# A change to a kernel

A Trainium2 kernel in raw Bass. Each change is traced through the code before it is run; then its result is given, and at the end why.

## The inputs

The reference program's inputs, by name, type and shape:

~~~text
L0_attn_x: float32 [1, 4096, 256]
L0_attn_ln_gamma: float32 [256]
L0_attn_ln_beta: float32 [256]
L0_attn_W_up: float32 [256, 256]
L0_attn_b_up: float32 [256]
L0_attn_conv_w: float32 [128, 1, 3]
L0_attn_conv_b: float32 [128]
L0_attn_W_delta: float32 [128, 128]
L0_attn_b_delta: float32 [128]
L0_attn_W_B: float32 [128, 64]
L0_attn_W_C: float32 [128, 64]
L0_attn_A_log: float32 [128, 64]
L0_attn_D: float32 [128]
L0_attn_W_down: float32 [128, 256]
L0_attn_b_down: float32 [256]
L0_ffn_gate: float32 [256, 8]
L0_ffn_experts_w1: float32 [8, 256, 1024]
L0_ffn_experts_w2: float32 [8, 1024, 256]
L0_ffn_experts_w3: float32 [8, 256, 1024]
~~~

## The kernel

This version passes the check below. Parts that the changes do not touch are left out, as marked.

~~~python
from contextlib import ExitStack
import numpy as np
import concourse.bass as bass
from concourse import mybir
P = 128
T, D, E, I, N = 4096, 256, 8, 1024, 64
NT = T // P
CH = 512
NC = T // CH
TC = CH // P
PAIRS = P // 2
QUADS = PAIRS // 4
PAIR_COUNT = NC * PAIRS
SLOT = P
FULL = 2 * T // SLOT
TILES = FULL + E - 1
KS = I // P
STEPS = KS // 2
SW = 2 * SLOT
WROW = 2 * 2 * P + D
BLOCKS = 2 * NT
BATCH = 4
BATCHES = BLOCKS // BATCH
TR = 4
H_RING, P_RING, B_RING, D_RING = 8, 8, 2, 4
EARLY_SETS, SETS = 3, 7
YH_RING = 6
EPS = 1e-5
# ... lines 29 to 35 stand in the diff
LOAD_OF = dict(step=4, out=2, rows=1, down=2, delta=2, b=2, c=2)
WORK_AFTER = dict(conv=("pairs", 10), add=("pairs", 12), tanh=("pairs", 15), sigmoid=("pairs", 17), silu=("pairs", 19),
                  right=("pairs", 20),
                  exp=("delta", 2), ln=("delta", 3),
# ... lines 40 to 81 left out
        for name, (kind, after) in WORK_AFTER.items():
# ... lines 83 to 87 left out
def mamba_and_experts(nc, x, gam, bet, w_up, b_up, conv_w, conv_b, w_dl, b_dl, w_b2, w_c2, a_log,
                      dvec, w_dn, b_dn, gate, w_all, c_ident, c_upper, c_pick, c_win, c_first,
                      c_start, c_token, out):
    with ExitStack() as ctx:
        def sb(name, shape, dt=F32):
            return ctx.enter_context(nc.sbuf_tensor(name, shape, dt))
        def sem(name):
            return ctx.enter_context(nc.semaphore(name))
        xn_d = nc.dram_tensor("xn_d", [T, D], F32).ap()
        results = nc.dram_tensor("results", [2 * T + TILES * P, D], F32).ap()
        delta_d = nc.dram_tensor("delta_d", [P, T], F32).ap()
        parts_d = nc.dram_tensor("parts_d", [2, P, T], F32).ap()
        xn = sb("xn", [P, NT, D])
# ... lines 101 to 110 left out
        a_neg = sb("a_neg", [P, PAIRS])
# ... lines 112 to 116 left out
        iota = sb("iota", [P, P])
        tiles = sb("tiles", [P, TILES])
# ... lines 119 to 142 left out
        ones, first, start, token = (hid[:, 3, a:b] for a, b in ((0, P), (P, P + E), (P + E, P + E + TILES),
# ... lines 144 to 149 left out
        def yh_row(c):
            return (YH_RING - 1 - c % YH_RING) * TC
        prob, slot_hi, slot_lo, goal = (route[:, 2 * k:2 * k + 2, :] for k in range(4))
        ring = arena[:, :].rearrange("p (r t) -> p r t", t=CH)
        colsT = (xgT[:, :, :, :].rearrange("p (x a) h t -> p x (a h t)", x=2), ring[:, 22:24, :])
        h_ring, p_ring = ring[:, 0:H_RING, :], ring[:, H_RING:H_RING + P_RING, :]
        b_ring = ring[:, H_RING + P_RING:H_RING + P_RING + B_RING, :]
# ... lines 157 to 163 stand in the diff
            return (xg, o_sb)[b % 2][:, :, :].rearrange("p s c -> p (s c)").rearrange("p (n c) -> p n c", c=P)
        def hots(b):
            home = ring[:, 8 + 2 * (b % 2):10 + 2 * (b % 2), :].rearrange("p a t -> p (a t)")
            return home[:, 0:BATCH * 2 * TILES].rearrange("p (n a h) -> p n a h", n=BATCH, a=2)
        def blocks(rep, b):
            return rep[:, b // (NT // BATCH), (b * BATCH) % NT:(b * BATCH) % NT + BATCH]
# ... lines 170 to 191 left out
        banks = [ctx.enter_context(nc.psum_tensor(f"bank{i}", [P, 512], F32)) for i in range(8)]
        a_bank, du_bank, y_bank = banks[0:2], banks[2:4], banks[4]
        gu_bank, o_bank = banks[5:7], banks[7]
        def last_bank(c, h):
            return banks[2 * (c % 2) + h]
        def bank_of(turn):
            return gu_bank[NUMBER[turn] % 2]
# ... lines 199 to 208 stand in the diff
        s_equal, s_val, s_hot, s_perm, s_placed = (sem(k) for k in ("s_equal", "s_val", "s_hot", "s_perm", "s_placed"))
        s_gatew, s_tapset = sem("s_gatew"), sem("s_tapset")
        s_cv, s_cvs, s_taps, s_first_sum, s_tanh, s_sig, s_u, s_sr = (sem(k) for k in ("s_cv", "s_cvs", "s_taps", "s_first_sum", "s_tanh", "s_sig", "s_u", "s_sr"))
        s_dp, s_bc, s_bcev, s_sp, s_dlt, s_hi = (sem(k) for k in ("s_dp", "s_bc", "s_bcev", "s_sp", "s_dlt", "s_hi"))
        s_partd = sem("s_partd")
        s_stack = [sem("s_stack0"), sem("s_stack1")]
        s_dl = [sem(f"s_dl{i}") for i in range(D_RING)]
        s_sel, s_exp, s_bm, s_scan = (sem(k) for k in ("s_sel", "s_exp", "s_bm", "s_scan"))
        s_carry, s_hc, s_red, s_gated = (sem(k) for k in ("s_carry", "s_hc", "s_red", "s_gated"))
        s_dn, s_add, s_bias = (sem(k) for k in ("s_dn", "s_add", "s_bias"))
        s_w = [sem(f"s_w{i}") for i in range(KS)]
        s_xg, s_tr = sem("s_xg"), sem("s_tr")
        s_gu, s_xgT, s_th, s_gt, s_ue, s_hid = (sem(k) for k in ("s_gu", "s_xgT", "s_th", "s_gt", "s_ue", "s_hid"))
        s_o, s_oev = sem("s_o"), sem("s_oev")
        s_res = sem("s_res")
        s_ld = [sem(f"s_ld{k}") for k in range(NC)]
        s_again = sem("s_again")
        s_st = [sem(f"s_st{k}") for k in range(4)]
        s_f, s_tf, s_mix, s_fin = (sem(k) for k in ("s_f", "s_tf", "s_mix", "s_fin"))
# ... lines 228 to 230 left out
        def ge(eng, s, n):
            if n > 0:
                eng.wait_ge(s, n)
        block = ctx.enter_context(nc.Block())
        @block.sync
        def _(sp):
            sp.dma_start(ident[:, :], c_ident).then_inc(s_first, 16)
            sp.dma_start(gsb[:, :, :], gate.rearrange("(h p) e -> p h e", p=P)).then_inc(s_first, 16)
            sp.dma_start(token[:, :], c_token).then_inc(s_first, 16)
            sp.dma_start(cpick, c_pick).then_inc(s_first, 16)
# ... lines 241 to 243 left out
            for dst, src in ((upper, c_upper), (win[:, :], c_win.rearrange("(c n) w -> n c w", c=2)),
# ... lines 245 to 247 left out
                             (a_neg[:, :], a_log.rearrange("(c n) k -> n c k", c=2)),
                             (vec[:, 0:2], gam), (vec[:, 2:4], bet), (vec[:, 4:6], b_up),
                             (vec[:, 6:9], conv_w), (vec[:, 9:10], conv_b), (vec[:, 10:11], b_dl),
# ... lines 251 to 257 stand in the diff
                sp.wait_ge(s_dlt, (c + 1) * KD)
                sp.dma_start(delta_d[:, cols(c)], stage("dlt")).then_inc(s_partd, 16)
                for n, name in enumerate(("hi", "lo")):
                    sp.dma_start(parts_d[n, :, cols(c)], stage(name)).then_inc(s_partd, 16)
            def load_stack(c):
                sp.wait_ge(s_partd, STORES * (c + 1))
# ... lines 264 to 268 left out
            def load_weights(i, steps):
# ... lines 270 to 278 left out
                with sp.Else():
                    for k in slots:
                        ge(sp, s_o, STEPS * (i - 1) + k // 2 + 1)
                        sp.sem_inc(s_w[k], 16)
# ... lines 283 to 289 left out
            sp.wait_ge(s_table, 1)
            sp.wait_ge(s_ytr, YH_RING)
            load_weights(0, (0, 1))
            sp.wait_ge(s_ytr, NC)
            load_weights(0, (2, 3))
            for s in range(PAIR_COUNT):
# ... lines 296 to 304 left out
                if s == RESULTS_AT:
                    sp.wait_ge(s_o, STEPS * TILES)
                    sp.wait_ge(s_res, 16 * TILES)
                    for c in range(EARLY_SETS):
                        load_results(c)
                if s == AGAIN_AT:
                    sp.wait_ge(s_bm, (NC - 1) * PAIRS)
                    sp.wait_ge(s_hc, (NC - 1) * PAIRS)
                    sp.wait_ge(s_partd, STORES * NC)
                    sp.wait_ge(s_red, QUADS * (NC - 1) + 1)
                if s >= AGAIN_AT and (s - AGAIN_AT) % 5 == 0 and s < AGAIN_AT + 5 * NC:
                    c = (s - AGAIN_AT) // 5
                    sp.dma_start(x_again[c], x[0, cols(c), :].rearrange("(n p) c -> p n c", p=P)).then_inc(s_again, 16)
            sp.wait_ge(s_gated, NC)
            sp.wait_ge(s_carry, NC * QUADS)
            for c in range(EARLY_SETS, SETS):
                load_results(c)
            for c in range(NC):
                sp.wait_ge(s_fin, 2 * c + 2)
                sp.dma_start(out[0, cols(c), :].rearrange("(n p) c -> p n c", p=P), out_rows(c)).then_inc(s_st[c % 4], 16)
                if c + SETS < NC:
                    load_results(c + SETS)
            for k in range(4):
# ... lines 328 to 340 stand in the diff
                                        bass.IndirectOffsetOnAxis(source[:, i:i + 1], 0)).then_inc(s_xg, 16)
            def state_by_c(s):
                c = s // PAIRS
                if s % PAIRS == 0:
                    pool.wait_ge(s_bcev, 2 * c + 2)
                if s == 0:
                    pool.wait_ge(s_perm, BATCHES)
                pool.wait_ge(s_scan, s + 1)
                ge(pool, s_red, (s - P_RING) // 4 + 1)
                pool.tensor_tensor(p_ring[:, s % P_RING, :], h_ring[:, s % H_RING, :], of_chunk(c_rep, c, 2),
                                   ALU.mult).then_inc(s_hc, 1)
            def bias_rows(c):
                pool.wait_ge(s_xst, 16 * 4)
                rows = xn[:, c * TC:(c + 1) * TC, 0:D]
                pool.tensor_tensor(rows, rows, bdn[:, :].unsqueeze(1).broadcast_to([P, TC, D]), ALU.add).then_inc(s_bias, 1)
            def hidden(i, j):
# ... lines 357 to 360 left out
                pool.tensor_tensor(hid[:, k % 4, :], gt[:, k % 2, :], ue[:, k % 2, :], ALU.mult).then_inc(s_hid, 1)
# ... lines 362 to 381 left out
            def silu_of_left(c):
# ... lines 383 to 385 left out
                pool.tensor_tensor(stage("u"), stage("thl"), stage("cv"), ALU.mult).then_inc(s_u, 1)
            def gate_of_right(c):
                pool.wait_ge(s_sig, 2 * c + 2)
                ge(pool, s_dn, 2 * (c - 1))
                pool.tensor_tensor(sr[:, c % 2, :], stage("thr"), b_rep[:, cols(c)], ALU.mult).then_inc(s_sr, 1)
            def delta_sum(c, part):
                base = KD * c
                if part == 0:
                    pool.wait_ge(s_sp, KS_P * c + 5)
                    pool.tensor_tensor(stage("dlt"), stage("dlt"), stage("ln"), ALU.add).then_inc(s_dlt, 1)
                elif part == 1:
                    pool.wait_ge(s_sp, KS_P * c + 6)
                    pool.tensor_tensor(stage("wm"), stage("wm"), stage("ex"), ALU.subtract).then_inc(s_dlt, 1)
                elif part == 2:
                    pool.wait_ge(s_dlt, base + 2)
                    pool.tensor_tensor(stage("dlt"), stage("dlt"), stage("wm"), ALU.subtract).then_inc(s_dlt, 1)
                else:
                    pool.wait_ge(s_dlt, base + 3)
                    pool.wait_ge(s_u, c + 1)
                    pool.tensor_tensor(stage("du"), stage("dlt"), stage("u"), ALU.mult).then_inc(s_dlt, 1)
            def low_part(c):
                pool.wait_ge(s_hi, c + 1)
# ... lines 408 to 420 stand in the diff
            for s in range(PAIR_COUNT):
                if s:
                    state_by_c(s - 1)
# ... lines 424 to 442 left out
            for c in range(NC):
                pool.wait_ge(s_ld[c], 32)
                pool.tensor_tensor(result_rows(c, 0), result_rows(c, 0), result_rows(c, 1), ALU.add).then_inc(s_f, 1)
        @block.scalar
        def _(act):
            def pick_columns(part):
                chosen = cpick.rearrange("p (a c) -> p a c", c=2).unsqueeze(2).broadcast_to([P, QUADS, N, 2])
                return act.activation(pick[:, part * QUADS:(part + 1) * QUADS, :].rearrange("p a (n c) -> p a n c", c=2),
                                      chosen, ACT.Identity, scale=mask[:, part:part + 1])
# ... lines 452 to 457 stand in the diff
                for h in range(2):
                    ins = act.activation(colsT[c % 2][:, h, :], banks[2 * (c % 2) + h][:, :], ACT.Copy)
                ins.then_inc(s_xev, 1)
            def evict_logits(c):
                act.wait_ge(s_logit, c + 1)
                ge(act, s_lback, c - 1)
                act.activation(logits_T[:, c % 2, :], (y_bank, o_bank)[c % 2][:, 0:P], ACT.Copy).then_inc(s_lcopy, 1)
            def make_taps():
                act.wait_ge(s_setup, 1)
                for tap in range(3):
                    act.activation(taps[:, tap, :], ident[:, :], ACT.Identity, scale=half[:, tap:tap + 1])
                act.activation(taps[:, 3, :], ident[:, :], ACT.Identity, scale=vec[:, 11:12]).then_inc(s_tapset, 1)
            act.wait_ge(s_first, 16 * FIRSTS)
            act.wait_ge(s_mask, 2)
            pick_columns(0)
            pick_columns(1).then_inc(s_pick, 1)
            roots = {0: 0, 1: 1, 3: 2, 5: 3}
# ... lines 475 to 480 stand in the diff
                evict_x(c)
                if c:
                    evict_logits(c - 1)
                if c == 5:
                    make_taps()
            def scale_rows(c):
                ge(act, s_ytr, c - YH_RING + 1)
                for n in range(c * TC, (c + 1) * TC):
                    ins = act.activation(yh[:, yh_row(c) + n % TC, :], xn[:, n, :], ACT.Identity, scale=rs2[:, n:n + 1])
                ins.then_inc(s_yh, 1)
            def evict_columns(c):
                act.wait_ge(s_ytr, c + 1)
                if c < 2:
                    act.wait_ge(s_logit, NC - 1 + c)
                ge(act, s_lr, c - 1)
                for h in range(2):
                    ins = act.activation(colsT[c % 2][:, h, :], banks[h][:, :], ACT.Identity,
                                         bias=vec[:, 2 + h:3 + h], scale=vec[:, h:h + 1])
                ins.then_inc(s_yev, 1)
            def evict_halves(c):
                left, right = half_banks(c)
                act.wait_ge(s_lr, c + 1)
                act.activation(c_rep[:, c, 2:CH + 2], left[:, :], ACT.Identity, bias=vec[:, 4:5])
                if c < NC - 1:
                    act.activation(c_rep[:, c + 1, 0:2], left[:, CH - 2:CH], ACT.Identity, bias=vec[:, 4:5])
                act.activation(b_rep[:, cols(c)], right[:, :], ACT.Identity, bias=half[:, 4:5], scale=0.5).then_inc(s_lrev, 1)
            def evict_conv(c):
                act.wait_ge(s_cv, c + 1)
                act.activation(stage("cv"), product_bank(c, "conv")[:, :], ACT.Identity, bias=half[:, 3:4]).then_inc(s_cvs, 1)
            def tap_product(c, part):
                if part == 0:
                    act.wait_ge(s_partd, STORES * c)
                    act.wait_ge(s_lrev, c + 1)
                tap = 2 - part
                act.activation(stage(("cv", "thl", "thr")[part]), of_chunk(c_rep, c, tap), ACT.Identity,
                               bias=0.0 if part else half[:, 3:4], scale=half[:, tap:tap + 1]).then_inc(s_taps, 1)
# ... lines 517 to 522 left out
            def sigmoids(c, part):
                act.wait_ge(s_tanh, 2 * c + 1 + part)
                name = ("thl", "thr")[part]
                act.activation(stage(name), stage(name), ACT.Identity, bias=1.0).then_inc(s_sig, 1)
            def softplus(c, part):
                if part == 0:
                    act.wait_ge(s_dp, c + 1)
                    act.activation(stage("ex"), product_bank(c, "delta")[:, :], ACT.Abs, bias=vec[:, 10:11]).then_inc(s_sp, 1)
                    act.activation(stage("dlt"), product_bank(c, "delta")[:, :], ACT.Relu, bias=vec[:, 10:11]).then_inc(s_sp, 1)
                elif part == 1:
                    act.wait_ge(s_sp, KS_P * c + 1)
                    act.activation(stage("ex"), stage("ex"), ACT.Exp, scale=-1.0).then_inc(s_sp, 1)
                elif part == 2:
                    act.wait_ge(s_sp, KS_P * c + 3)
                    act.activation(stage("wm"), stage("ex"), ACT.Identity, bias=1.0).then_inc(s_sp, 1)
                    act.activation(stage("ln"), stage("ex"), ACT.Ln, bias=1.0).then_inc(s_sp, 1)
                else:
                    act.wait_ge(s_sp, KS_P * c + 4)
                    act.activation(stage("wm"), stage("wm"), ACT.Identity, bias=-1.0).then_inc(s_sp, 1)
# ... lines 542 to 544 left out
            def evict_b(c):
                act.wait_ge(s_bc, 2 * c + 1)
                act.wait_ge(s_sr, c + 1)
                act.activation(b_rep[:, cols(c)], product_bank(c, "b")[:, :], ACT.Copy).then_inc(s_bcev, 1)
            def evict_c(c):
                act.wait_ge(s_bc, 2 * c + 2)
                act.activation(of_chunk(c_rep, c, 2), product_bank(c, "c")[:, :], ACT.Copy).then_inc(s_bcev, 1)
            def load_delta(s):
                c, ch = s // PAIRS, 32 * (s % 4) + 2 * ((s % PAIRS) // 4)
                if s % PAIRS == 0:
                    act.wait_ge(s_partd, STORES * (c + 1))
# ... lines 556 to 561 stand in the diff
                               ).then_inc(s_xgT, 1)
            def tanh_and_up(i, j):
                k, bank = STEPS * i + j, bank_of(("step", i, j))
                act.wait_ge(s_gu, k + 1)
                ge(act, s_gt, k)
                act.activation(th[:, :], bank[:, 0:SW], ACT.Tanh, scale=0.5).then_inc(s_th, 1)
                ge(act, s_hid, k - 1)
                act.activation(ue[:, k % 2, :], bank[:, SW:2 * SW], ACT.Copy).then_inc(s_ue, 1)
            def evict_out(i):
                act.wait_ge(s_o, STEPS * (i + 1))
                if i == 0:
                    act.wait_ge(s_placed, 5)
                ge(act, s_res, 16 * i)
                act.activation(o_sb[:, i % 2, :], o_bank[:, 0:D], ACT.Identity, scale=weight[:, i:i + 1]).then_inc(s_oev, 1)
            def save_carry(q):
                act.wait_ge(s_scan, 4 * q + 4)
# ... lines 578 to 596 left out
            act.wait_ge(s_stat, 40)
            scale_rows(0)
            evict_logits(NC - 1)
            scale_rows(1)
# ... lines 601 to 606 stand in the diff
            for part in range(2):
# ... lines 608 to 615 stand in the diff
            softplus(0, 0)
            softplus(0, 1)
            evict_b(0)
            softplus(0, 2)
            softplus(0, 3)
            evict_columns(3)
            evict_halves(2)
            evict_c(0)
            scale_rows(4)
            high_part(0)
# ... lines 626 to 648 stand in the diff
                    elif name == "tanh":
                        tanhs(c, r)
                    elif name == "sigmoid":
                        sigmoids(c, r)
                    elif name in ("exp", "ln", "less"):
                        softplus(c, 1 + ("exp", "ln", "less").index(name))
# ... lines 655 to 663 left out
            act.wait_ge(s_scan, PAIR_COUNT)
            for c in range(NC):
                act.wait_ge(s_f, c + 1)
                ge(act, s_fin, 2 * (c - 1))
                for h in range(2):
                    act.activation(last_bank(c, h)[:, :].rearrange("p (n c) -> p n c", c=D),
                                   half_rows(result_rows(c, 0), h), ACT.Tanh, scale=0.5).then_inc(s_tf, 1)
        @block.vector
        def _(v):
# ... lines 673 to 683 left out
            v.tensor_tensor(mask[:, :], quarter[:, 0:2], quarter[:, 2:4], ALU.add).then_inc(s_mask, 1)
            n_st = [0]
            def stat_step(ins):
                n_st[0] += 1
                ins.then_inc(s_stat, 1)
                v.wait_ge(s_stat, n_st[0])
# ... lines 690 to 695 left out
            for q in range(4):
                own = slice(8 * q, 8 * q + 8)
                v.wait_ge(s_x[q], 16)
                for n in range(8 * q, 8 * q + 8):
                    ins = v.bn_stats(stat[:, n, :], xn[:, n, :])
                stat_step(ins)
                for n in range(8 * q, 8 * q + 8):
                    ins = v.bn_aggr(mv[:, n, :], stat[:, n, :])
                stat_step(ins)
# ... lines 705 to 714 stand in the diff
                        v.tensor_copy(wbc[:, m, :].rearrange("p (n c) -> p n c", c=2), w_in[:, m, 0:N].unsqueeze(2).broadcast_to([P, N, 2]))
                    v.tensor_scalar(half[:, 0:3], vec[:, 6:9], 0.5, None, ALU.mult)
                    v.tensor_scalar(half[:, 3:4], vec[:, 9:10], 0.5, None, ALU.mult)
                    v.tensor_scalar(half[:, 4:5], vec[:, 5:6], 0.5, None, ALU.mult).then_inc(s_setup, 1)
            stat_step(v.tensor_tensor(ve2, mv[:, :, 1], rs, ALU.mult))
            stat_step(v.tensor_tensor(ve2, ve2, rs, ALU.mult))
            stat_step(v.tensor_scalar(ve2, ve2, EPS, None, ALU.add))
            v.wait_ge(s_root, 5)
            refine(rs2[:, :], root2, ve2)
            n_rt = [0]
            def link(ins):
                n_rt[0] += 1
                ins.then_inc(s_rt, 1)
                v.wait_ge(s_rt, n_rt[0])
# ... lines 729 to 734 left out
            m1, m2, den = small(2, NT), ring[:, 17, 32:64], ring[:, 17, 64:96]
            apart, ratio = small(3, NT), small(4, NT)
            descend = first[:, :].unsqueeze(1).broadcast_to([P, NT, E])
            for m in range(2):
                ins = v.tensor_copy(ne(lg)[:, 16 * m:16 * m + 16, :], gu_bank[m][:, :].rearrange("p (n k) -> p n k", k=32)[:, :, 0:E])
            link(ins)
            def one_hot(top, hot):
                link(v.tensor_reduce(top, ne(lg), AX.X, ALU.max))
                link(v.tensor_tensor(ne(cand), ne(lg), wide(top), ALU.is_equal))
                link(v.tensor_tensor(ne(cand), ne(cand), descend, ALU.mult))
                link(v.tensor_reduce(den, ne(cand), AX.X, ALU.max))
                link(v.tensor_tensor(ne(hot), ne(cand), wide(den), ALU.is_equal))
            one_hot(m1, hot1)
            link(v.scalar_tensor_tensor(out=lg, in0=hot1, scalar=-3.0e38, in1=lg, op0=ALU.mult, op1=ALU.add))
# ... lines 749 to 755 stand in the diff
            v.wait_ge(s_cnt, 2)
            v.wait_ge(s_ones, 1)
            link(v.tensor_tensor_scan(out=incl, data0=small(11), data1=y_bank[:, 256:512], initial=0.0,
                                      op0=ALU.mult, op1=ALU.add))
            link(v.tensor_tensor(excl, incl, y_bank[:, 256:512], ALU.subtract))
            link(v.tensor_tensor(cnt, iv[:, :, NT - 1], xv[:, :, 0], ALU.subtract))
            te = ring[:, 12:14, :].rearrange("p a t -> p (a t)")[:, 0:E * TILES].rearrange("p (e t) -> p e t", t=TILES)
            link(v.tensor_tensor(te, start[:, :].unsqueeze(1).broadcast_to([P, E, TILES]),
                                 cnt.unsqueeze(2).broadcast_to([P, E, TILES]), ALU.is_lt))
            link(v.tensor_reduce(need, te, AX.X, ALU.add))
            link(v.tensor_scalar(pad, need, float(SLOT), None, ALU.mult))
            link(v.tensor_tensor_scan(out=ends, data0=ones[:, 0:E], data1=pad, initial=0.0, op0=ALU.mult, op1=ALU.add))
            link(v.tensor_tensor(shift, ends, pad, ALU.subtract))
# ... lines 769 to 804 stand in the diff
                v.tensor_scalar(place[:, :], goals, 0.5, None, ALU.is_lt).then_inc(s_placed, 1)
                v.tensor_copy(weight[:, :], weights)
                v.wait_ge(s_placed, 1)
                v.scalar_tensor_tensor(out=place[:, :], in0=tiles[:, :], scalar=beyond[:, :], in1=place[:, :],
                                       op0=ALU.add, op1=ALU.mult).then_inc(s_placed, 1)
                v.wait_ge(s_placed, 2)
                v.scalar_tensor_tensor(out=place[:, :], in0=goals, scalar=-1.0, in1=place[:, :],
                                       op0=ALU.add, op1=ALU.add).then_inc(s_placed, 1)
                v.wait_ge(s_placed, 3)
                v.tensor_copy(dest[:, :], place[:, :]).then_inc(s_placed, 1)
                v.wait_ge(s_placed, 4)
                v.tensor_scalar(source[:, :], dest[:, :], T - 1, None, ALU.bitwise_and).then_inc(s_placed, 1)
            v.wait_ge(s_aneg, 1)
            v.tensor_scalar(a_neg[:, :], a_neg[:, :], -1.0, None, ALU.mult).then_inc(s_setup, 1)
# ... lines 819 to 835 left out
            def mult(s):
                c = s // PAIRS
                if s % PAIRS == 0:
                    v.wait_ge(s_bcev, 2 * c + 1)
# ... lines 840 to 885 left out
            def mix(c):
# ... lines 887 to 889 left out
                for h in range(2):
                    v.wait_ge(s_tf, 2 * c + h + 1)
                    v.scalar_tensor_tensor(out=chain[h], in0=chain[h], scalar=1.0, in1=half_rows(result_rows(c, 0), h),
                                           op0=ALU.add, op1=ALU.mult).then_inc(s_mix, 1)
                for h in range(2):
                    v.wait_ge(s_mix, 4 * c + h + 1)
                    v.scalar_tensor_tensor(out=chain[h], in0=chain[h], scalar=0.5,
                                           in1=half_rows(xn[:, c * TC:(c + 1) * TC, :], h),
                                           op0=ALU.mult, op1=ALU.mult).then_inc(s_mix, 1)
                for h in range(2):
                    v.wait_ge(s_mix, 4 * c + h + 3)
                    v.tensor_tensor(half_rows(out_rows(c), h), chain[h], half_rows(x_again[c], h), ALU.add).then_inc(s_fin, 1)
# ... lines 902 to 908 left out
        def _(pe):
            pe.wait_ge(s_first, 16 * FIRSTS)
            def transpose_chunk(src, n0, pair):
                for h in range(2):
                    for n in range(TC):
                        ins = pe.transpose(pair[h][:, n * P:(n + 1) * P], src[:, n0 + n, h * P:(h + 1) * P], ident[:, :])
                return ins
            def logits(c):
# ... lines 917 to 919 left out
                for h in range(2):
                    for n in range(TC):
                        ins = pe.matmul(bank[32 * n:32 * n + 32, 0:P], wide_gate[:, h, :], colsT[c % 2][:, h, n * P:(n + 1) * P],
                                        start=(h == 0), stop=(h == 1), skip_group_check=True)
                ins.then_inc(s_logit, 1)
            def logits_back(c):
                pe.wait_ge(s_lcopy, c + 1)
                pe.transpose(gu_bank[c // 4][:, (c % 4) * P:(c % 4 + 1) * P], logits_T[:, c % 2, :], ident[:, :]).then_inc(s_lback, 1)
            for k in range(TURNING):
# ... lines 929 to 935 stand in the diff
                    logits(c - 1)
                if c > 1:
                    logits_back(c - 2)
            def transpose_y(c):
                pe.wait_ge(s_yh, c + 1)
                if c == 0:
                    pe.wait_ge(s_xev, NC - 1)
                else:
                    pe.wait_ge(s_yev, c)
                transpose_chunk(yh, yh_row(c), banks[0:2]).then_inc(s_ytr, 1)
            def left_right(c, between=()):
                pe.wait_ge(s_yev, c + 1)
                if c == 0:
# ... lines 949 to 955 stand in the diff
                                        start=(h == 0), stop=(h == 1))
                    if m == 0:
                        for b in between:
                            place_batch(b)
                ins.then_inc(s_lr, 1)
            def product(c, kind):
                if kind == "conv":
                    pe.wait_ge(s_tapset, 1)
                    pe.wait_ge(s_lcopy, NC)
                    pe.wait_ge(s_lrev, c + 1)
                    for tap in range(3):
                        ins = pe.matmul(product_bank(c, kind)[:, :], taps[:, tap, :], of_chunk(c_rep, c, tap),
                                        start=(tap == 0), stop=(tap == 2))
                    ins.then_inc(s_cv, 1)
# ... lines 970 to 974 left out
                elif c == 0:
                    pe.wait_ge(s_bcev, 1)
                w = wdl[:, :] if kind == "delta" else wbc[:, "bc".index(kind), :]
                pe.matmul(product_bank(c, kind)[:, :], w, stage("u"), start=True, stop=True).then_inc(s_dp if kind == "delta" else s_bc, 1)
# ... lines 979 to 985 stand in the diff
                                    start=(b == 0 and n == 0), stop=(b == BATCHES - 1 and n == BATCH - 1))
                ins.then_inc(s_perm, 1)
            pe.wait_ge(s_cst, 16 * CONSTS)
# ... lines 989 to 996 left out
            pe.matmul(y_bank[:, 256:512], ones[:, :], small(7), start=True, stop=True).then_inc(s_cnt, 1)
# ... lines 998 to 1001 left out
            pe.wait_ge(s_setup, 1)
            product(0, "delta")
            left_right(2)
            product(0, "b")
            place_batch(0)
# ... lines 1007 to 1019 stand in the diff
            pe.wait_ge(s_pick, 1)
            pe.wait_ge(s_table, 1)
            live = {}
            def if_live(tile, products, bank, done):
# ... lines 1024 to 1029 left out
                    products().then_inc(done, 1)
                with pe.Else():
                    pe.matmul(bank[:, 0:2], ident[:, :], ident[:, 0:2], start=True, stop=True).then_inc(done, 1)
            def reduce_quad(q):
# ... lines 1034 to 1040 stand in the diff
                    pe.matmul(y_bank[:, :], taps[:, 3, :], stage("u"), start=True, stop=False, skip_group_check=True)
                for g in range(4):
                    ins = pe.matmul(y_bank[32 * g:32 * g + 32, :], win[:, 30 - 2 * i:62 - 2 * i],
                                    p_ring[:, (4 * q + g) % P_RING, :], start=False, stop=(i == QUADS - 1),
                                    skip_group_check=True)
                ins.then_inc(s_red, 1)
            def down(c, h):
                pe.wait_ge(s_gated, c + 1)
                for n in range(2):
                    ins = pe.matmul(bank_of(("down", c, h))[:, n * D:(n + 1) * D], sr[:, c % 2, (2 * h + n) * P:(2 * h + n + 1) * P],
                                    wdn[:, :], start=True, stop=True)
                ins.then_inc(s_dn, 1)
            def expert_out(k):
# ... lines 1054 to 1057 left out
                def products():
                    for m in range(2):
                        ins = pe.matmul(o_bank[:, 0:D], hid[:, k % 4, m * SLOT:(m + 1) * SLOT], wring[:, 2 * r + m, 4 * P:WROW],
# ... lines 1061 to 1063 left out
            def transpose_rows(i):
                bank = bank_of(("rows", i, 0))
                pe.wait_ge(s_xg, 16 * (i + 1))
                def products():
                    for h in range(2):
                        ins = pe.transpose(bank[:, h * SLOT:(h + 1) * SLOT], xg[:, i % 2, h * P:(h + 1) * P], ident[:, :])
                    return ins
                if_live(i, products, bank, s_tr)
            def gate_and_up(i, j):
# ... lines 1073 to 1077 left out
                def products():
                    for r in range(2):
                        for m in range(2):
                            for h in range(2):
                                ins = pe.matmul(bank[:, m * SW + r * SLOT:m * SW + (r + 1) * SLOT],
                                                wring[:, 2 * j + r, (2 * m + h) * P:(2 * m + h + 1) * P],
                                                xgT[:, i % 2, h, :], start=(h == 0), stop=(h == 1))
                    return ins
                if_live(i, products, bank, s_gu)
            def spread(s):
                c, g, i16 = s // PAIRS, s % 4, (s % PAIRS) // 4
                if s % PAIRS == 0:
# ... lines 1090 to 1096 stand in the diff
            def bank_free(n):
                if n < 2:
                    pe.wait_ge(s_lrev, NC)
# ... lines 1100 to 1109 left out
                else:
                    pe.wait_ge(s_bcev, 2 * t + 1 + "bc".index(kind))
            def turns(here):
                for turn in here:
# ... lines 1114 to 1121 left out
                        gate_and_up(t, k)
                    elif kind == "down":
                        down(t, k)
# ... lines 1125 to 1132 stand in the diff
                turns(BY_PAIR[s])
            reduce_quad(PAIR_COUNT // 4 - 1)
            turns(BY_PAIR[PAIR_COUNT])
# ... lines 1136 to 1167 left out
~~~

## The check

Each version is built for the chip and then run in the instruction-level simulator with its race detector on. The run must end, and the outputs must be finite and agree with the reference within bounds. A version can fail by a data race, a semaphore race, a deadlock, NaN or inf, wrong values, a read of memory that it has not written, or a refusal by the build. The simulator fills memory that was never written with NaN and refuses most reads of bytes that still belong to an earlier tile. The race detector takes semaphore waits and drains, with what follows from them, as order. Queue order serves between TensorE's matmuls and transposes, except in the row-tile case below; on another engine it does not order a compute instruction's write after an earlier compute instruction's read, whatever the distance. It also counts as data races, when nothing orders them, two engines on one PSUM bank and 32-partition quadrant, reads included; two matmuls from different row tiles of one tiling mode into one bank and quadrant; and two Pool instructions in which different Q7 cores both read or both write the same 16 partitions, the cores being counted from each operand's start partition. A wait on an engine's compute instruction covers its earlier compute instructions. Most reads of SBUF or PSUM bytes last written under another tensor's name are refused, padding included.

## Change 1, to the kernel above

~~~diff
--- before.py
+++ after.py
@@ -29,7 +29,7 @@
 F32, F32R, I32, U32 = mybir.dt.float32, mybir.dt.float32r, mybir.dt.int32, mybir.dt.uint32
 ALU, ACT, AX = mybir.AluOpType, mybir.ActivationFunctionType, mybir.AxisListType
 MOE_FIRST = 1
-SHARED = (1, 5, 7, 9, 11, 13, 15)
+SHARED = (5, 7, 9, 11, 13, 15)
 LONG_TILES = 67
 LONG, SHORT, EXTRA = 7, 4, 18
 STEP_PAIR, OUT_PAIR, ROWS_PAIR = ((0, 2, 4, 5), (0, 1, 2, 3)), ((3, 6, 8, 8), (4, 4, 6, 6)), (6, 2)
@@ -157,7 +157,7 @@
         dl_ring = ring[:, H_RING + P_RING + B_RING:H_RING + P_RING + B_RING + D_RING, :]
         stat = ring[:, 14, 0:6 * NT].rearrange("p (n k) -> p n k", k=6)
         mv = ring[:, 14, 192:192 + 2 * NT].rearrange("p (n k) -> p n k", k=2)
-        rs, ve, root, ve2, root2 = (ring[:, 14, 256 + NT * k:256 + NT * (k + 1)] for k in range(5))
+        rs, ve, root, ve2, root2, shift_by = (ring[:, 14, 256 + NT * k:256 + NT * (k + 1)] for k in range(6))
         def small(k, n=NT * E):
             return ring[:, 16 + k // 2, (k % 2) * 256:(k % 2) * 256 + n]
         def columns(b):
@@ -199,10 +199,10 @@
         def product_bank(c, kind):
             return bank_of((kind, c, 0)) if c else banks[7]
         def half_banks(c):
-            return banks[2:4] if c % 2 == 0 else gu_bank
+            return (y_bank, o_bank) if c == NC - 1 else banks[2:4] if c in (0, 2, 4) else gu_bank
         s_x = [sem(f"s_x{i}") for i in range(4)]
         s_first, s_cst, s_ones, s_mask, s_pick, s_xst = (sem(k) for k in ("s_first", "s_cst", "s_ones", "s_mask", "s_pick", "s_xst"))
-        s_setup, s_aneg, s_norm1, s_yh, s_stat, s_root = (sem(k) for k in ("s_setup", "s_aneg", "s_norm1", "s_yh", "s_stat", "s_root"))
+        s_setup, s_aneg, s_norm1, s_norm2, s_shift, s_yh, s_stat, s_root = (sem(k) for k in ("s_setup", "s_aneg", "s_norm1", "s_norm2", "s_shift", "s_yh", "s_stat", "s_root"))
         s_xtr, s_xev, s_ytr, s_yev = (sem(k) for k in ("s_xtr", "s_xev", "s_ytr", "s_yev"))
         s_lr, s_lrev, s_logit, s_lcopy, s_lback = (sem(k) for k in ("s_lr", "s_lrev", "s_logit", "s_lcopy", "s_lback"))
         s_rt, s_rex, s_rex2, s_cnt, s_slot, s_table = (sem(k) for k in ("s_rt", "s_rex", "s_rex2", "s_cnt", "s_slot", "s_table"))
@@ -251,7 +251,8 @@
                              (vec[:, 11:12], dvec), (bdn[:, :], b_dn.partition_broadcast(P))):
                 sp.dma_start(dst, src).then_inc(s_cst, 16)
             for q in range(4):
-                sp.wait_ge(s_norm1, 2 * q + 2)
+                sp.wait_ge(s_norm1, q + 1)
+                sp.wait_ge(s_norm2, q + 1)
                 sp.dma_start(xn_d[1024 * q:1024 * q + 1024, :].rearrange("(n p) c -> p n c", p=P),
                              xn[:, 8 * q:8 * q + 8, :]).then_inc(s_xst, 16)
             def store_parts(c):
@@ -328,13 +329,6 @@
                 sp.wait_ge(s_st[k], 16 * NC // 4)
         @block.gpsimd
         def _(pool):
-            def values_of_halves(b):
-                pool.wait_ge(s_equal, SHARED.index(b) + 1)
-                shape = [P, BATCH, TILES]
-                goals, weights = hots(b)[:, :, 0, :], hots(b)[:, :, 1, :]
-                pool.tensor_tensor(goals, weights, blocks(goal, b).unsqueeze(2).broadcast_to(shape), ALU.mult).then_inc(s_val, 1)
-                pool.wait_ge(s_val, 2 * SHARED.index(b) + 1)
-                pool.tensor_tensor(weights, weights, blocks(prob, b).unsqueeze(2).broadcast_to(shape), ALU.mult).then_inc(s_val, 1)
             def gather_rows(i):
                 ge(pool, s_tr, i)
                 pool.indirect_dma_start(xg[:, i % 2, :], None, xn_d,
@@ -408,13 +402,9 @@
                 pool.tensor_tensor(stage("lo").bitcast(F32R), stage("du"), stage("hi"), ALU.subtract).then_inc(s_dlt, 1)
             silu_of_left(0)
             gate_of_right(0)
-            pool.wait_ge(s_slot, 1)
-            values_of_halves(SHARED[0])
             for part in range(4):
                 delta_sum(0, part)
             low_part(0)
-            for b in SHARED[1:]:
-                values_of_halves(b)
             pool.wait_ge(s_placed, 5)
             pool.wait_ge(s_xst, 16 * 4)
             gather_rows(0)
@@ -452,6 +442,11 @@
             def first_root(q):
                 act.wait_ge(s_stat, 8 * q + 3)
                 act.activation(root[:, 8 * q:8 * q + 8], ve[:, 8 * q:8 * q + 8], ACT.Sqrt).then_inc(s_root, 1)
+            def normalise(q):
+                act.wait_ge(s_shift, q + 1)
+                for n in range(8 * q + TC, 8 * q + 8):
+                    ins = act.activation(xn[:, n, :], xn[:, n, :], ACT.Identity, bias=shift_by[:, n:n + 1], scale=rs[:, n:n + 1])
+                ins.then_inc(s_norm2, 1)
             def evict_x(c):
                 act.wait_ge(s_xtr, c + 1)
                 ge(act, s_logit, c - 1)
@@ -475,6 +470,8 @@
             for c in range(NC):
                 if c in roots:
                     first_root(roots[c])
+                if c % 2 == 0:
+                    normalise(c // 2)
                 if c == 7:
                     act.wait_ge(s_stat, 35)
                     act.activation(root2, ve2, ACT.Sqrt).then_inc(s_root, 1)
@@ -556,6 +553,17 @@
                 ge(act, s_exp, s - D_RING + 1)
                 act.dma_start(dl_ring[:, s % D_RING, :], delta_d[ch:ch + 2, cols(c)].unsqueeze(0).broadcast_to([N, 2, CH])
                               ).then_inc(s_dl[s % D_RING], 16)
+            def decay(s):
+                act.wait_ge(s_dl[s % D_RING], 16 * (s // D_RING + 1))
+                ge(act, s_scan, s - 1)
+                act.activation(a_bank[s % 2][:, :], dl_ring[:, s % D_RING, :], ACT.Exp,
+                               scale=a_neg[:, s % PAIRS:s % PAIRS + 1]).then_inc(s_exp, 1)
+            def values_of_halves(b):
+                act.wait_ge(s_equal, b + 1)
+                for n in range(BATCH):
+                    act.activation(hots(b)[:, n, 0, :], hots(b)[:, n, 1, :], ACT.Identity, scale=blocks(goal, b)[:, n:n + 1])
+                    ins = act.activation(hots(b)[:, n, 1, :], hots(b)[:, n, 1, :], ACT.Identity, scale=blocks(prob, b)[:, n:n + 1])
+                ins.then_inc(s_val, 1)
             def evict_rows(i):
                 act.wait_ge(s_tr, i + 1)
                 act.activation(xgT[:, i % 2, :, :].rearrange("p h t -> p (h t)"), bank_of(("rows", i, 0))[:, 0:SW], ACT.Copy
@@ -601,6 +609,8 @@
             evict_columns(0)
             scale_rows(2)
             act.activation(a_neg[:, :], a_neg[:, :], ACT.Exp).then_inc(s_aneg, 1)
+            act.wait_ge(s_rex, 1)
+            act.activation(small(4, NT), small(3, NT), ACT.Exp).then_inc(s_rex2, 1)
             evict_halves(0)
             evict_columns(1)
             evict_conv(0)
@@ -608,8 +618,6 @@
                 tanhs(0, part)
             for part in range(2):
                 sigmoids(0, part)
-            act.wait_ge(s_rex, 1)
-            act.activation(small(4, NT), small(3, NT), ACT.Exp).then_inc(s_rex2, 1)
             evict_halves(1)
             evict_columns(2)
             scale_rows(3)
@@ -626,23 +634,33 @@
             evict_columns(4)
             scale_rows(5)
             evict_halves(3)
-            for c in range(4, NC):
-                if c + 1 < NC:
-                    evict_columns(c + 1)
-                if c + 2 < NC:
-                    scale_rows(c + 2)
-                evict_halves(c)
-            act.wait_ge(s_setup, 2)
+            evict_columns(5)
             act.wait_ge(s_slot, 1)
             for s in range(D_RING - 1):
                 load_delta(s)
+            values_of_halves(5)
+            evict_halves(4)
+            scale_rows(6)
+            evict_columns(6)
+            values_of_halves(7)
+            scale_rows(7)
+            values_of_halves(9)
+            evict_halves(5)
+            values_of_halves(11)
+            evict_columns(7)
+            values_of_halves(13)
+            act.wait_ge(s_setup, 2)
+            act.wait_ge(s_yev, NC)
+            for s in range(2):
+                decay(s)
+            values_of_halves(15)
+            evict_halves(6)
+            evict_halves(7)
             for s in range(PAIR_COUNT):
                 if s + D_RING - 1 < PAIR_COUNT:
                     load_delta(s + D_RING - 1)
-                act.wait_ge(s_dl[s % D_RING], 16 * (s // D_RING + 1))
-                ge(act, s_scan, s - 1)
-                act.activation(a_bank[s % 2][:, :], dl_ring[:, s % D_RING, :], ACT.Exp,
-                               scale=a_neg[:, s % PAIRS:s % PAIRS + 1]).then_inc(s_exp, 1)
+                if s >= 2:
+                    decay(s)
                 for name, c, r in WORK[s]:
                     if name == "conv":
                         tap_product(c, r)
@@ -705,10 +723,11 @@
                 stat_step(v.tensor_scalar(ve[:, own], mv[:, own, 1], EPS, None, ALU.add))
                 v.wait_ge(s_root, q + 1)
                 refine(rs[:, own], root[:, own], ve[:, own])
-                for n in range(8 * q, 8 * q + 8):
+                v.scalar_tensor_tensor(out=shift_by[:, own], in0=mv[:, own, 0], scalar=-1.0, in1=rs[:, own],
+                                       op0=ALU.mult, op1=ALU.mult).then_inc(s_shift, 1)
+                for n in range(8 * q, 8 * q + TC):
                     ins = v.tensor_scalar(xn[:, n, :], xn[:, n, :], mv[:, n, 0:1], rs[:, n:n + 1], ALU.subtract, ALU.mult)
-                    if n % TC == TC - 1:
-                        ins.then_inc(s_norm1, 1)
+                ins.then_inc(s_norm1, 1)
                 if q == 2:
                     v.wait_ge(s_cst, 16 * CONSTS)
                     for m in range(2):
@@ -749,7 +768,15 @@
             one_hot(m2, hot2)
             v.tensor_tensor(apart, m2, m1, ALU.subtract).then_inc(s_rex, 1)
             v.tensor_tensor(msk.rearrange("p (e n) -> p n e", n=NT), ne(hot1), ne(hot2), ALU.add).then_inc(s_cnt, 1)
-            link(v.memset(small(11), 1.0))
+            v.memset(small(11), 1.0)
+            v.tensor_copy(tiles[:, :], start[:, :])
+            for k in range(2):
+                v.tensor_scalar(goal[:, k, :], token[:, :], float(k * T + 1), None, ALU.add)
+            v.wait_ge(s_rex2, 1)
+            link(v.tensor_scalar(den, ratio, 1.0, None, ALU.add))
+            link(v.reciprocal(den, den))
+            link(v.tensor_scalar(prob[:, 0, :], den, 0.5, None, ALU.mult))
+            link(v.tensor_tensor(prob[:, 1, :], prob[:, 0, :], ratio, ALU.mult))
             incl, excl, slotf, tmp = small(8), small(9), small(10), small(1)
             iv, xv, sv = (a.rearrange("p (e n) -> p e n", n=NT) for a in (incl, excl, slotf))
             cnt, pad, ends, shift, need = (ring[:, 17, 96 + 8 * k:104 + 8 * k] for k in range(5))
@@ -769,36 +796,29 @@
             link(v.tensor_tensor(shift, shift, xv[:, :, 0], ALU.subtract))
             link(v.tensor_tensor(slotf, excl, y_bank[:, 0:256], ALU.add))
             link(v.tensor_tensor(sv, sv, shift.unsqueeze(2).broadcast_to([P, E, NT]), ALU.add))
-            v.tensor_copy(tiles[:, :], start[:, :])
             for k, hot in enumerate((hot1, hot2)):
                 link(v.tensor_tensor(ne(tmp), ne(hot), slotf.rearrange("p (e n) -> p n e", n=NT), ALU.mult))
                 link(v.tensor_reduce(slot_hi[:, k, :], ne(tmp), AX.X, ALU.add))
-            whole = ring[:, 17, 320:320 + 2 * NT].rearrange("p (k n) -> p k n", k=2).bitcast(U32)
-            link(v.tensor_copy(whole, slot_hi))
-            link(v.tensor_scalar(whole, whole, P - 1, None, ALU.bitwise_and))
-            link(v.tensor_copy(slot_lo, whole))
-            link(v.tensor_tensor(slot_hi, slot_hi, slot_lo, ALU.subtract))
-            v.wait_ge(s_rex2, 1)
-            link(v.tensor_scalar(den, ratio, 1.0, None, ALU.add))
-            link(v.reciprocal(den, den))
-            link(v.tensor_scalar(prob[:, 0, :], den, 0.5, None, ALU.mult))
-            v.tensor_tensor(prob[:, 1, :], prob[:, 0, :], ratio, ALU.mult)
-            for k in range(2):
-                ins = v.tensor_scalar(goal[:, k, :], token[:, :], float(k * T + 1), None, ALU.add)
-            ins.then_inc(s_slot, 1)
+            whole = ring[:, 17, 320:320 + 2 * NT].rearrange("p (k n) -> p k n", k=2)
+            link(v.tensor_scalar(whole, slot_hi, (1.0 - P) / 2, 1.0 / P, ALU.add, ALU.mult))
+            link(v.tensor_scalar(whole, whole, 2.0 ** 23, None, ALU.add))
+            link(v.tensor_scalar(whole, whole, -2.0 ** 23, float(P), ALU.add, ALU.mult))
+            link(v.tensor_tensor(slot_lo, slot_hi, whole, ALU.subtract))
+            v.tensor_copy(slot_hi, whole).then_inc(s_slot, 1)
             def one_hots(b):
                 v.wait_ge(s_slot, 1)
                 ge(v, s_perm, b - 1)
+                shape = [P, BATCH, TILES]
+                goals, weights = hots(b)[:, :, 0, :], hots(b)[:, :, 1, :]
+                v.tensor_tensor(weights, blocks(slot_hi, b).unsqueeze(2).broadcast_to(shape),
+                                tiles[:, :].unsqueeze(1).broadcast_to(shape), ALU.is_equal).then_inc(s_equal, 1)
+                ins = v.tensor_tensor(columns(b), blocks(slot_lo, b).unsqueeze(2).broadcast_to([P, BATCH, P]),
+                                      iota[:, :].unsqueeze(1).broadcast_to([P, BATCH, P]), ALU.is_equal)
                 if b not in SHARED:
-                    for n in range(BATCH):
-                        for m, rep in enumerate((goal, prob)):
-                            v.tensor_scalar(hots(b)[:, n, m, :], tiles[:, :], blocks(slot_hi, b)[:, n:n + 1], blocks(rep, b)[:, n:n + 1],
-                                            ALU.is_equal, ALU.mult)
-                else:
-                    v.tensor_tensor(hots(b)[:, :, 1, :], blocks(slot_hi, b).unsqueeze(2).broadcast_to([P, BATCH, TILES]),
-                                    tiles[:, :].unsqueeze(1).broadcast_to([P, BATCH, TILES]), ALU.is_equal).then_inc(s_equal, 1)
-                v.tensor_tensor(columns(b), blocks(slot_lo, b).unsqueeze(2).broadcast_to([P, BATCH, P]),
-                                iota[:, :].unsqueeze(1).broadcast_to([P, BATCH, P]), ALU.is_equal).then_inc(s_hot, 1)
+                    v.wait_ge(s_equal, b + 1)
+                    v.tensor_tensor(goals, weights, blocks(goal, b).unsqueeze(2).broadcast_to(shape), ALU.mult)
+                    ins = v.tensor_tensor(weights, weights, blocks(prob, b).unsqueeze(2).broadcast_to(shape), ALU.mult)
+                ins.then_inc(s_hot, 1)
             def placed():
                 goals, weights = y_bank[:, 0:TILES], y_bank[:, TILES:2 * TILES]
                 v.wait_ge(s_perm, BATCHES)
@@ -929,7 +949,7 @@
                 pe.matmul(o_bank[:, 0:P], ident[:, :], ident[:, :], start=True, stop=True)
             pe.wait_ge(s_gatew, 1)
             for c in range(NC):
-                pe.wait_ge(s_norm1, c + 1)
+                pe.wait_ge((s_norm1, s_norm2)[c % 2], c // 2 + 1)
                 ge(pe, s_xev, c - 1)
                 transpose_chunk(xn, c * TC, banks[2 * (c % 2):2 * (c % 2) + 2]).then_inc(s_xtr, 1)
                 if c > 0:
@@ -949,7 +969,11 @@
                     pe.wait_ge(s_xev, NC)
                 elif c == 1:
                     pe.wait_ge(s_rt, 1)
-                ge(pe, s_lrev, c - 1)
+                if c == NC - 1:
+                    pe.wait_ge(s_placed, 3)
+                    pe.wait_ge(s_bcev, 2)
+                else:
+                    ge(pe, s_lrev, c if c == NC - 2 else c - 1)
                 for m, bank in enumerate(half_banks(c)):
                     for h in range(2):
                         ins = pe.matmul(bank[:, :], wup[:, h, m * P:(m + 1) * P], colsT[c % 2][:, h, :],
@@ -979,7 +1003,7 @@
             def place_batch(b):
                 pe.wait_ge(s_hot, b + 1)
                 if b in SHARED:
-                    pe.wait_ge(s_val, 2 * SHARED.index(b) + 2)
+                    pe.wait_ge(s_val, SHARED.index(b) + 1)
                 for n in range(BATCH):
                     ins = pe.matmul(y_bank[:, 0:2 * TILES], columns(b)[:, n, :],
                                     hots(b)[:, n, :, :].rearrange("p a h -> p (a h)"),
@@ -1007,13 +1031,14 @@
             transpose_y(3)
             product(0, "c")
             place_batch(1)
+            transpose_y(4)
+            left_right(3)
             place_batch(2)
             placed_to = 3
-            for c in range(3, NC):
-                if c + 1 < NC:
-                    transpose_y(c + 1)
-                left_right(c, range(placed_to, min(placed_to + 2, BATCHES)))
-                upto = min(placed_to + (5 if c == 5 else 4), BATCHES)
+            for c in range(4, NC - 1):
+                transpose_y(c + 1)
+                left_right(c, range(placed_to, placed_to + 2))
+                upto = placed_to + (5 if c == 5 else 4)
                 for b in range(placed_to + 2, upto):
                     place_batch(b)
                 placed_to = upto
@@ -1034,7 +1059,7 @@
                 i = q % QUADS
                 pe.wait_ge(s_hc, 4 * q + 4)
                 if q == 0:
-                    pe.wait_ge(s_placed, 3)
+                    pe.wait_ge(s_lrev, NC)
                 if i == 0:
                     ge(pe, s_gated, q // QUADS)
                     pe.wait_ge(s_u, q // QUADS + 1)
@@ -1090,7 +1115,7 @@
                     pe.wait_ge(s_stack[c % 2], 32 * (c // 2 + 1))
                     pe.wait_ge(s_bcev, 2)
                 if s == 0:
-                    pe.wait_ge(s_lrev, NC - 1)
+                    pe.wait_ge(s_lrev, 5)
                 ge(pe, s_bm, s - 1)
                 pe.matmul(du_bank[s % 2][:, :], pick[:, QUADS * (g % 2) + i16, :], stack[:, c % 2, g // 2, :],
                           start=True, stop=True).then_inc(s_sel, 1)
@@ -1125,8 +1150,10 @@
                     else:
                         product(t, kind)
             spread(0)
+            spread(1)
+            left_right(NC - 1)
             for s in range(PAIR_COUNT):
-                if s + 1 < PAIR_COUNT:
+                if 2 <= s + 1 < PAIR_COUNT:
                     spread(s + 1)
                 if s % 4 == 3 and s >= 7:
                     reduce_quad((s - 7) // 4)
~~~

### Trace

1. Hunks in order.
- SHARED drops batch 1, leaving six batches.
- `shift_by` is added in ring row 14, columns 416 to 447.
- `half_banks` gives chunk 7 to `(y_bank, o_bank)`, chunks 0, 2, 4 to banks 2 and 3, and the rest to `gu_bank`.
- `s_norm2` and `s_shift` are new. SP waits on both norms.
- Pool loses `values_of_halves` and its `s_slot` wait.
- ACT gains `normalise`, `decay` and `values_of_halves`. The ratio Exp moves earlier, and the late evictions are interleaved with batches.
- DVE normalises only the even chunk of each quarter and writes `shift_by`. Router steps are reordered, and `slot_lo` is found by rounding instead of a bit mask.
- `one_hots` builds an indicator in `weights` and multiplies it in place.
- PE: norm waits, `left_right` waits, `s_val` count, loop 4 to 6, `reduce_quad` and `spread` waits, `left_right(7)` after `spread(1)`.

2. Does `shift_by` overlap anything? Index 5 gives 256 + 160 = 416 up to 448, inside a 512-column row. `stat`, `mv` and the five earlier slices end at 416. Row 14 is p_ring slot 6, first used by the state loop, far later. No overlap.

3. Is `normalise(q)` ordered? DVE waits in `stat_step` before `shift_by` is formed. The counts confirm that `refine` is linked: `first_root` waits `8 * q + 3`, so the refinement takes the other five. `shift_by` reads `mv` and `rs` and increments `s_shift`. ACT waits `s_shift, q + 1`, so `rs`, `shift_by` and the DVE statistics reads of xn are complete. For q = 0 ACT writes n = 4 to 7 and DVE n = 0 to 3, which are disjoint. PE waits `(s_norm1, s_norm2)[c % 2], c // 2 + 1`: c = 0 gives norm1 at 1, c = 3 gives norm2 at 2, c = 7 gives norm2 at 4. `scale_rows(1)` reads ACT's own rows, but `evict_x` waited `s_xtr`, which follows PE's norm wait. The values agree: x·rs − mean·rs.

4. Can the earlier ratio Exp block ACT? It waits `s_rex`, which DVE gives after reading the logits in `gu_bank`. `evict_logits(NC - 1)` precedes it on ACT. `left_right(1)` itself waits `s_rt, 1`, so PE must return the logits before that. Lines 989 to 996 are left out, so the exact PE order there is not visible.

5. Is the rounding right? For slot = 128a + r, (slot − 63.5)/128 = a + (r − 63.5)/128, whose fraction lies strictly within ±0.5. Adding 2^23 rounds it to a. At a = 0 and r = 0 the sum is 2^23 − 0.496, where the spacing is 0.5, so it would round to 2^23 − 0.5 in fp32 and give a = −0.5. That looks like a fault; the next step checks it.

6. Correction and bound: −63.5/128 = −0.49609. Below 2^23 the neighbours are 2^23 − 0.5 and 2^23, and the nearer one is 2^23 − 0.5. After the next instruction `whole` is −0.5 · 128 = −64, so `slot_lo` would be r + 64 and `slot_hi` −64, whenever a = 0 and r is below about 32. Whether slots start at 0 is decided by the scan, `shift` and `c_upper`; `place` subtracts one from token goals, not from slots. `slotf` adds `excl`, `y_bank[:, 0:256]` and `shift`. If `c_upper` is inclusive, slots start at 1, and the offset `(1.0 - P) / 2` would then be misplaced at r = 0 no differently. The constant is on a left-out line, so this remains a possible wrong value.

7. `one_hots(b)` for b = 0, not in SHARED. `v.tensor_tensor(weights, ... is_equal).then_inc(s_equal, 1)`, then columns, then `v.wait_ge(s_equal, b + 1)`. The read of `weights` after its write is therefore ordered. Next come two adjacent DVE instructions:
`v.tensor_tensor(goals, weights, ..., ALU.mult)` reads `weights`;
`ins = v.tensor_tensor(weights, weights, ..., ALU.mult)` overwrites the same bytes.
What orders the overwrite after the first read? The first of the pair increments nothing, and no wait stands between them. The check states that queue order on an engine other than TensorE does not order a write after an earlier read, whatever the distance. The page on VectorE in the Trainium skill says that its drain is a start-to-start gap and not a visibility fence. The wait on `s_equal` precedes both instructions and cannot cover the first one. This write-after-read pair is unordered on every schedule, at b = 0 already.

8. Does ACT have the same shape? `values_of_halves(5)` waits `s_equal, 6`. For n = 0 it runs `act.activation(hots(b)[:, n, 0, :], hots(b)[:, n, 1, :], ...)`, which reads half 1, and then an activation whose output is `hots(b)[:, n, 1, :]`. Nothing is waited on between. The removed Pool form had `pool.wait_ge(s_val, 2 * SHARED.index(b) + 1)` exactly there. That is a second unordered pair.

9. Could a deadlock come before? DVE reaches `s_slot` after `s_rex2` and the count matmul. PE at c = 4 places batches 3 and 4, then 5 and 6. Batch 5 needs `s_val` 1, which ACT gives before `evict_halves(4)`. At c = 5 batches 7 to 11 need values 7, 9, 11; `evict_columns(6)` and `scale_rows(7)` come in between with their inputs available (`s_ytr` 7 is already met). At c = 6 batches 12 to 15 need values 13 and 15. `decay` waits `s_dl` loaded by ACT itself and `s_scan` at 0. No cycle appears in the printed lines.

10. Bank reuse. `decay(0)` writes bank 0 after `s_yev, NC`, which covers the evictions of banks 0 and 1. `left_right(7)` takes y_bank after `s_placed` 3, which also covers the copy of `weights`, and bank 7 after `s_bcev` 2. `left_right(6)` waits `s_lrev` 6 for `gu_bank`, last used by chunk 5. `spread(0)` waits `s_lrev` 5, covering chunk 4 in banks 2 and 3. `reduce_quad(0)` waits `s_lrev, NC` before y_bank. These hold.

11. Weighing. The in-place multiply in `one_hots(0)` is unordered on every schedule and precedes any output comparison. The same gap repeats on ACT at batch 5. The rounding doubt is conditional and would show only in the final values. The forecast is a data race on the `hots` half of batch 0, in ring rows 8 and 9.

Verdict before the run: it fails with a data race (chance of passing: 8 in 100).

### Result

The version produced NaN or inf.

~~~text
NonfiniteError: results has 3584 nan elements, 2.734375%
~~~

## Trying a fix

Steps 5 and 6 found it. Slots 0 to 31 round to a half and match no tile, so their `results` rows are never written. The message's 3584 NaN elements are 14 rows of D = 256, 2.734375% of 512 rows. The constant needs unit spacing on both sides.

~~~diff
--- before.py
+++ after.py
@@ -562,5 +562,8 @@
                 act.wait_ge(s_equal, b + 1)
                 for n in range(BATCH):
-                    act.activation(hots(b)[:, n, 0, :], hots(b)[:, n, 1, :], ACT.Identity, scale=blocks(goal, b)[:, n:n + 1])
+                    ins = act.activation(hots(b)[:, n, 0, :], hots(b)[:, n, 1, :], ACT.Identity, scale=blocks(goal, b)[:, n:n + 1])
+                ins.then_inc(s_val, 1)
+                act.wait_ge(s_val, 2 * SHARED.index(b) + 1)
+                for n in range(BATCH):
                     ins = act.activation(hots(b)[:, n, 1, :], hots(b)[:, n, 1, :], ACT.Identity, scale=blocks(prob, b)[:, n:n + 1])
                 ins.then_inc(s_val, 1)
@@ -802,6 +805,6 @@
             whole = ring[:, 17, 320:320 + 2 * NT].rearrange("p (k n) -> p k n", k=2)
             link(v.tensor_scalar(whole, slot_hi, (1.0 - P) / 2, 1.0 / P, ALU.add, ALU.mult))
-            link(v.tensor_scalar(whole, whole, 2.0 ** 23, None, ALU.add))
-            link(v.tensor_scalar(whole, whole, -2.0 ** 23, float(P), ALU.add, ALU.mult))
+            link(v.tensor_scalar(whole, whole, 3.0 * 2.0 ** 22, None, ALU.add))
+            link(v.tensor_scalar(whole, whole, -3.0 * 2.0 ** 22, float(P), ALU.add, ALU.mult))
             link(v.tensor_tensor(slot_lo, slot_hi, whole, ALU.subtract))
             v.tensor_copy(slot_hi, whole).then_inc(s_slot, 1)
@@ -817,5 +820,5 @@
                 if b not in SHARED:
                     v.wait_ge(s_equal, b + 1)
-                    v.tensor_tensor(goals, weights, blocks(goal, b).unsqueeze(2).broadcast_to(shape), ALU.mult)
+                    link(v.tensor_tensor(goals, weights, blocks(goal, b).unsqueeze(2).broadcast_to(shape), ALU.mult))
                     ins = v.tensor_tensor(weights, weights, blocks(prob, b).unsqueeze(2).broadcast_to(shape), ALU.mult)
                 ins.then_inc(s_hot, 1)
@@ -1004,5 +1007,5 @@
                 pe.wait_ge(s_hot, b + 1)
                 if b in SHARED:
-                    pe.wait_ge(s_val, SHARED.index(b) + 1)
+                    pe.wait_ge(s_val, 2 * SHARED.index(b) + 2)
                 for n in range(BATCH):
                     ins = pe.matmul(y_bank[:, 0:2 * TILES], columns(b)[:, n, :],
~~~

Around 3 * 2^22 the fp32 spacing is one, so every slot rounds to its tile, 0 to 31 included, and no tie arises. `link` orders the DVE pair, and two `s_val` counts per batch order the ACT pair, with PE's wait raised to match. The remaining risk is a race or a circular wait resting on left-out lines. Chance of passing: 80 in 100.

The patched version passed the check.

The run confirms the rounding by `3.0 * 2.0 ** 22`; the patched version was not run on a chip. It cures the fault and keeps the change's aims. `link` and the second `s_val` count per batch add order whose need no run showed: the first run reported no race, and no run tested these hunks alone. The check's rule on queue order, as printed, does ask for both.

## Why change 1 failed

The rule is fp32 spacing: it is 1 from 2^23 up to 2^24 but 0.5 just below 2^23. Adding and subtracting 2^23 is therefore sure to round a value to a whole number only where the sum stays from 2^23 up to 2^24; below 2^23 it may leave a half. Before the change `whole` was an integer copy masked with `P - 1`, which has no such edge. The VectorE page of the Trainium skill says that the engine computes in fp32, so a chip would lose the same rows and read whatever the buffer held (not run).

The trace in hindsight. Step 5 found the −0.5 and step 6 the −64, but step 6 wrongly made it conditional: "Whether slots start at 0 is decided by the scan". A first slot of 1 would still leave 1 to 31 in the failing range, as step 6's own bound "below about 32" shows. Step 6 also did not follow −64 onward through `is_equal` to zero goals, the `beyond` rows and unwritten `results`, so it called the outcome a possible wrong value rather than NaN.

Steps 7 and 8 forecast a race on `weights` as certain. The failing run reported none. The patched version orders both pairs, so its pass cannot show that they needed it. The failing run does refute the forecast: both pairs had run before SP read `results` and the run stopped on NaN, though by the check's rule queue order does not order a write after an earlier read on these engines. Step 11 ranked an unconfirmed finding above the real one. It also said that the rounding "would show only in the final values", but the run stopped on NaN in `results`.

To carry over. Where a change rounds by adding and subtracting 2^23 in fp32, check the sign of the rounded value, because the spacing is 0.5 just below 2^23. Then follow a wrong index to the rows that go unwritten.
